# A change to a kernel

A Trainium2 kernel in raw Bass. Each change is traced through the code before it is run; then its result is given, and at the end why.

## The inputs

From the reference program:

~~~python
kernel_name = 'mk_seq_preln_d1_jaxref_r8_f59ed2'
_drawn_inputs = setup_inputs
def setup_inputs(seed: int=0):
    np.random.seed(seed)
    _w = jnp.asarray
    def _L0_attn_setup():
        import jax, jax.numpy as jnp
        import numpy as np
        NUM_HEADS = 16
        def _stablemax3_s(x):
            pos = 1.0 + x * (1.0 + 0.5 * x * (1.0 + x / 3.0))
            neg = 1.0 / (1.0 - x * (1.0 - 0.5 * x * (1.0 - x / 3.0)))
            return jnp.where(x >= 0, pos, neg)
        def stablemax3(logits, axis=-1):
            logits = logits - jnp.max(logits, axis=axis, keepdims=True)
            s = _stablemax3_s(logits)
            return s / jnp.sum(s, axis=axis, keepdims=True)
        key = jax.random.key(seed)
        k1, k2, k3 = jax.random.split(key, 3)
        B, S, D = (2, 256, 128)
        x = jax.random.normal(k1, (B, S, D), dtype=jnp.float32)
        w_qkv = jax.random.normal(k2, (3 * D, D), dtype=jnp.float32) * 0.02
        w_out = jax.random.normal(k3, (D, D), dtype=jnp.float32) * 0.02
        b_out = jnp.zeros((D,), dtype=jnp.float32)
        return {'x': x, 'w_qkv': w_qkv, 'w_out': w_out, 'b_out': b_out}
    _L0_attn_in = _L0_attn_setup()
    def _L0_ffn_setup():
        import jax, jax.numpy as jnp
        import numpy as np
        B, S, D, F, E, K = (4, 256, 128, 512, 4, 2)
        key = jax.random.key(seed)
        k = jax.random.split(key, 6)
        x = jax.random.normal(k[0], (B, S, D), jnp.float32)
        router_w = jax.random.normal(k[1], (D, E), jnp.float32) * D ** (-0.5)
        router_b = jnp.zeros((E,), jnp.float32)
        w1 = jax.random.normal(k[2], (E, D, F), jnp.float32) * 0.02
        w3 = jax.random.normal(k[3], (E, D, F), jnp.float32) * 0.02
        w2 = jax.random.normal(k[4], (E, F, D), jnp.float32) * 0.02
        return {'x': x, 'router_w': router_w, 'router_b': router_b, 'w1': w1, 'w3': w3, 'w2': w2}
    _L0_ffn_in = _L0_ffn_setup()
    _d = {'L0_attn_x': _L0_attn_in['x'], 'L0_attn_w_qkv': _L0_attn_in['w_qkv'], 'L0_attn_w_out': _L0_attn_in['w_out'], 'L0_attn_b_out': _L0_attn_in['b_out'], 'L0_ffn_router_w': _L0_ffn_in['router_w'], 'L0_ffn_router_b': _L0_ffn_in['router_b'], 'L0_ffn_w1': _L0_ffn_in['w1'], 'L0_ffn_w3': _L0_ffn_in['w3'], 'L0_ffn_w2': _L0_ffn_in['w2']}
    _x0 = _d['L0_attn_x']
    _d['L0_attn_x'] = jax.random.normal(jax.random.fold_in(jax.random.key(seed), 1), (32, 256, 128), dtype=_x0.dtype)
    del _x0
    return _d
def setup_inputs(seed=0):
    import zlib
    import numpy as np
    out = dict(_drawn_inputs(seed))
    spreads = {'L0_attn_b_out': (0.0, 0.1), 'L0_ffn_router_b': (0.0, 0.8)}
    factors = {'L0_attn_w_qkv': 8.0,
     'L0_attn_w_out': 8.0,
     'L0_ffn_router_w': 8.0,
     'L0_ffn_w1': 6.373,
     'L0_ffn_w3': 6.343,
     'L0_ffn_w2': 6.352}
    for name, (base, spread) in spreads.items():
        noise = np.random.default_rng([zlib.crc32(name.encode()), seed]).standard_normal(out[name].shape)
        drawn = base * np.exp(spread * noise) if base else spread * noise
        out[name] = jnp.asarray(drawn.astype(out[name].dtype))
    for name, factor in factors.items():
        out[name] = (out[name] * factor).astype(out[name].dtype)
    return out
~~~

## The kernel

This version passes the check below. Parts that the changes do not touch are left out, as marked.

~~~python
import concourse.bass as bass
from concourse import mybir
from contextlib import ExitStack
def attention_then_experts_kernel(nc: bass.Bass, x: bass.AP, w_qkv: bass.AP, w_out: bass.AP, b_out: bass.AP,
                                  router_w: bass.AP, router_b: bass.AP, w1: bass.AP, w3: bass.AP, w2: bass.AP,
                                  out: bass.AP):
    F32 = mybir.dt.float32
    F32R = mybir.dt.float32r
    ALU = mybir.AluOpType
    ACT = mybir.ActivationFunctionType
    AX = mybir.AxisListType
    B, S, D = x.shape
    E, _, F = w1.shape
    H = 16
    HD = D // H
    SCALE = float(HD) ** -0.5
    EPS = 1e-5
    C = S // 128
    G = H // 4
    FB = F // 128
    NB = E * FB
    U = G * C
    TILE = 32
    STEP = 4
    MROW, MSTEP = 3, 16
    UP = NB // 2
    scratch = nc.dram_tensor("qk_scratch", [4, 128, S], F32).ap()
    gate_scratch = nc.dram_tensor("gate_scratch", [128, C * E], F32).ap()
    def row_to_all(ap, n):
        return bass.AP(ap.tensor, ap.offset, [[0, 128], [1, n]])
    ctx = ExitStack()
    with ctx:
        def sb(name, shape, dt=F32):
            return ctx.enter_context(nc.sbuf_tensor(name, shape, dt))
        def sem(name):
            return ctx.enter_context(nc.semaphore(name))
# ... lines 37 to 43 left out
        rw = sb("rw", [128, E])
        b_out_all = sb("b_out_all", [128, D])
        router_b_all = sb("router_b_all", [128, E])
        earlier = sb("earlier", [128, E, E])
        x_in = sb("x_in", [128, C, D])
# ... lines 49 to 55 left out
        v_pad = [sb(f"v_pad{i}", [128, C, H, 48]) for i in range(2)]
# ... lines 57 to 70 left out
        stats = sb("stats", [128, 2 * C, 6])
# ... lines 72 to 82 left out
        xn2_T = sb("xn2_T", [128, S])
# ... lines 84 to 88 left out
        logits = sb("logits", [128, C, E])
# ... lines 90 to 98 left out
        gates = [sb(f"gates{i}", [128, C, E]) for i in range(2)]
        sc = ctx.enter_context(nc.psum_tensor("sc", [128, 2, 4 * S], F32))
        banks = ctx.enter_context(nc.psum_tensor("banks", [128, 3, 2 * S], F32))
        up_b, up_a = banks[:, 0, :], banks[:, 1, :]
        pv = banks[:, 2, :].rearrange("p (a t) -> p a t", a=2)
        spare = banks[:, 1:3, :].rearrange("p a t -> p (a t)")
        misc = ctx.enter_context(nc.psum_tensor("misc", [128, 512], F32))
        b_bank = [banks[:, 2, :] if u in (3, 5, 7) else up_b for u in range(UP)]
        score_buf = [(sc[:, 0, :], sc[:, 1, :], spare)[u % 3] for u in range(U)]
        ld_proj = sem("ld_proj")
        ld_bias = sem("ld_bias")
        ld_ups = sem("ld_ups")
        ld_experts = sem("ld_experts")
        ident_ok = sem("ident_ok")
        consts_ok = sem("consts_ok")
        consts_v = sem("consts_v")
# ... lines 115 to 119 left out
        x_loaded = sem("x_loaded")
# ... lines 121 to 128 left out
        xn_ok = sem("xn_ok")
        xn2_ok = sem("xn2_ok")
        xnT_full = sem("xnT_full")
        xnT_ok = sem("xnT_ok")
# ... lines 133 to 136 left out
        v_full = sem("v_full")
        v_ok = sem("v_ok")
# ... lines 139 to 152 left out
        pv_full = sem("pv_full")
# ... lines 154 to 162 left out
        xn2_out = sem("xn2_out")
        xn2_hi_ok = sem("xn2_hi_ok")
        xn2_lo_ok = sem("xn2_lo_ok")
        lg_full = sem("lg_full")
        lg_ok = sem("lg_ok")
# ... lines 168 to 180 left out
        down_full = sem("down_full")
        acc_ok = sem("acc_ok")
        stored = [sem(f"stored{i}") for i in range(2)]
        STACKED = 16 * 7
        RANK = 2 + E.bit_length() - 1
        GATE = 4
        def no(i, off):
            return 2 * i + off
        def has(i, off):
            return not isinstance(i, int) or 0 <= no(i, off) < B
        def after(eng, s, count):
            if not isinstance(count, int) or count > 0:
                eng.wait_ge(s, count)
        def pair_count(i, off, each):
            return (i + off // 2 + 1) * each
        def over_batches(eng, half_a, half_b):
            for n in range(-2, 4):
                half_a(n // 2, n % 2)
                half_b(n // 2, n % 2)
            with eng.Fori(2, B // 2 - 1) as i:
                for off in range(2):
                    half_a(i, off)
                    half_b(i, off)
            for n in range(B - 2, B + 2):
                half_a(n // 2, n % 2)
                half_b(n // 2, n % 2)
        def blank_stacks(eng, par):
            if par == 0:
                eng.wait_ge(xn_ok, 1)
            eng.memset(q_stack[par][:].bitcast(F32), 0.0).then_inc(blank[par], 1)
            eng.memset(k_stack[par][:].bitcast(F32), 1.0).then_inc(blank[par], 1)
        def stack_rows(stack, r):
            return stack[r::STEP, :, :].bitcast(F32)
        def stack_part(part):
            return scratch[part].rearrange("(g e) t -> e g t", g=G)
        block = ctx.enter_context(nc.Block())
        @block.sync
        def _(sp):
            def other_weights():
                sp.dma_start(poly[:, 4, 0:3 * D].rearrange("p (s d) -> p s d", s=3),
                             w_qkv.rearrange("(s o) d -> o s d", s=3)).then_inc(ld_proj, 16)
                sp.dma_start(poly[:, 4, 3 * D:4 * D], w_out).then_inc(ld_proj, 16)
                sp.dma_start(b_out_all[:], row_to_all(b_out, D)).then_inc(ld_bias, 16)
                sp.dma_start(router_b_all[:], row_to_all(router_b, E)).then_inc(ld_bias, 16)
                sp.dma_start(rw[:], router_w).then_inc(ld_bias, 16)
            def expert_weights():
                sp.dma_start(hid[:, 0:NB // 2, :].rearrange("p (e k) t -> p e (k t)", e=E),
                             w1.rearrange("e d f -> d e f")).then_inc(ld_ups, 16)
                sp.dma_start(hid[:, NB // 2:NB, :].rearrange("p (e k) t -> p e (k t)", e=E),
                             w3.rearrange("e d f -> d e f")).then_inc(ld_ups, 16)
                sp.dma_start(w2_sb[:], w2.rearrange("e (c p) d -> p (e c) d", p=128)).then_inc(ld_experts, 16)
            def value(v):
                if not isinstance(v, int):
                    sp.compute_val(v)
                return v
            def address(offset):
                value(offset)
                value(offset * 4)
                return offset
            def batch_at(t, offset):
                return bass.AP(t.tensor, offset, [[D, 128], [128 * D, C], [1, D]])
            def first_half(i, off):
                n = no(i, off)
                par = (off + 1) % 2
                xn_used, x_from, y_from = value(n + 2), address((n + 2) * S * D), address(n * S * D)
                split, scratch_read, w_used = value(n + 2), value(pair_count(i, off, STACKED)), value(U * n)
                stored_qk, res_used = value(16 * (n + 2)), value(n)
                gates_at, gated_before = value(16 * (n - 1)), value(UP * (n - 2))
                if has(i, off + 2):
                    after(sp, xn_ok, xn_used)
                    sp.dma_start(x_in[:], batch_at(x, x_from)).then_inc(x_loaded, 16)
                if isinstance(i, int) and n == -2:
                    other_weights()
                if has(i, off + 1):
                    after(sp, qk_ok, split)
                    after(sp, stacked[1 - par], scratch_read)
                    sp.dma_start(scratch.rearrange("a p t -> p a t"),
                                 qk_split[:].rearrange("p a t -> p (a t)").rearrange(
                                     "p (a t) -> p a t", t=S).bitcast(F32)).then_inc(qk_stored, 16)
                if has(i, off - 2):
                    sp.wait_ge(gates_out, gates_at)
                    after(sp, gated, gated_before)
                    sp.dma_start(gate_all[:].rearrange("p t c e -> p (t c e)"),
                                 row_to_all(gate_scratch, 128 * C * E)).then_inc(gates_in, 16)
                if has(i, off + 1):
                    after(sp, w_full, w_used)
                    sp.wait_ge(qk_stored, stored_qk)
                    if isinstance(i, int) and 0 <= n + 1 < 2:
                        sp.wait_ge(blank[par], 2)
                    for r, part in enumerate((1, 3, 1)):
                        sp.dma_start(stack_rows(k_stack[par], r), stack_part(part)).then_inc(stacked[par], 16)
                    sp.dma_start(q_stack[par][MROW::MSTEP, :, :].bitcast(F32),
                                 no_maxima[:].unsqueeze(1).to_broadcast([8, G, S])).then_inc(stacked[par], 16)
                    for r, part in enumerate((0, 0, 2)):
                        if isinstance(i, int) and n == -1:
                            continue
                        sp.dma_start(stack_rows(q_stack[par], r), stack_part(part)).then_inc(stacked[par], 16)
                if isinstance(i, int) and n == -1:
                    sp.wait_ge(stacked[0], STACKED)
                    expert_weights()
                if has(i, off):
                    after(sp, xres_ok, res_used)
                    sp.dma_start(x_res[:], batch_at(x, y_from)).then_inc(xr_loaded, 16)
            def second_half(i, off):
                n = no(i, off)
                m_split_at = value(n + 2)
                added, out_at = value(n - 1), address((n - 2) * S * D)
                gates_at, gates_read = value(GATE * n), value(16 * (n - 1))
                if has(i, off + 1):
                    par = (off + 1) % 2
                    sp.wait_ge(m_ok, m_split_at)
                    sp.dma_start(q_stack[par][MROW::MSTEP, :, :].bitcast(F32), m_split[:]).then_inc(m_stacked[par], 16)
                if has(i, off - 2):
                    par = off % 2
                    sp.wait_ge(acc_ok, added)
                    sp.dma_start(batch_at(out, out_at), y_acc[par][:]).then_inc(stored[par], 16)
                if has(i, off - 1):
                    par = (off - 1) % 2
# ... lines 299 to 319 left out
            def gate_hidden(m, u):
                pool.wait_ge(hid_ok, UP * m + u + 1)
                h = hid[:, 2 * u:2 * u + 2, :].rearrange("p k (c t) -> p k c t", c=C)
                by_token = gate_all[:, :, :, 2 * u // FB].rearrange("p t c -> p c t")
                nc.gpsimd.tensor_tensor(h, h, by_token.unsqueeze(1).to_broadcast([128, 2, C, 128]),
                                        ALU.mult).then_inc(gated, 1)
            def low_weights(k, lo, hi):
                pool.wait_ge(w_hi_ok, k + 1)
                nc.gpsimd.tensor_tensor(lo[:].rearrange("p e f -> p (e f)"),
                                        hid[:, NB // 2 * k:NB // 2 * (k + 1), :].rearrange("p n t -> p (n t)"),
                                        hi[:].rearrange("p e f -> p (e f)").bitcast(F32),
                                        ALU.subtract).then_inc(split_ok, 1)
            def first_half(i, off):
                if has(i, off + 1) and not (isinstance(i, int) and no(i, off) == -1):
                    m = no(i, off) + 1
                    pool.wait_ge(qk_out, m)
                    after(pool, qk_stored, 16 * m)
                    nc.gpsimd.tensor_tensor(qk_split[:, 0, :], qk[:], zero[:].to_broadcast([128, 2 * S]),
                                            ALU.add).then_inc(qk_hi_ok, 1)
                    pool.wait_ge(qk_hi_ok, m + 1)
                    nc.gpsimd.tensor_tensor(qk_split[:, 1, :], qk[:], qk_split[:, 0, :].bitcast(F32),
                                            ALU.subtract).then_inc(qk_ok, 1)
                if isinstance(i, int) and no(i, off) == 0:
                    low_weights(0, w1_lo, w1_hi)
                    low_weights(1, w3_lo, w3_hi)
                if has(i, off - 2):
                    m = no(i, off) - 2
                    pool.wait_ge(gates_in, 16 * (m + 1))
                    for u in range(UP - 1):
                        gate_hidden(m, u)
# ... lines 350 to 424 left out
        def _(act):
            def first_half(i, off):
                n = no(i, off)
                if has(i, off - 2):
                    act.preload_act_table_set("silu_and_others")
                def square(u):
                    if not has(i, off):
                        return
                    k = U * n + u
                    act.wait_ge(w_full, k + 1)
                    after(act, poly_ok, k - 1 if u > 1 else k - u)
                    nc.scalar.activation(w_sq[:, u % 2, :], sc[:, u % 2, :], ACT.Square).then_inc(sq_ok, 1)
                def silu(u):
                    if not has(i, off - 2):
                        return
                    k = UP * (n - 2) + u
                    act.wait_ge(a_full, k + 1)
                    after(act, hid_ok, k - 1 if u > 1 else k - u)
                    nc.scalar.activation(silu_a[:, u % 2, :], up_a[:], ACT.Silu).then_inc(silu_ok, 1)
                silu(0)
                if isinstance(i, int) and n == -1:
                    act.wait_ge(qk_stored, 16)
                    act.wait_ge(blank[0], 2)
                    for r, part in enumerate((0, 0, 2)):
                        nc.scalar.dma_start(stack_rows(q_stack[0], r), stack_part(part)).then_inc(stacked[0], 16)
                square(0)
                square(1)
                if has(i, off - 1):
                    act.wait_ge(pv_full, G * n)
                    after(act, oq_full, n - 1)
                    nc.scalar.copy(o_T[:], pv).then_inc(o_ok, 1)
                silu(1)
                square(2)
                silu(2)
                square(3)
                silu(3)
                square(4)
                silu(4)
                square(5)
                if has(i, off - 1):
                    m = n - 1
                    act.wait_ge(attnT_full, m + 1)
                    after(act, res_full, m)
                    nc.scalar.copy(attn_T[:], misc[:, 0:S]).then_inc(attnT_ok, 1)
                silu(5)
                square(6)
                silu(6)
                square(7)
                silu(7)
            def second_half(i, off):
# ... lines 475 to 477 left out
                def log_of(g):
                    act.wait_ge(poly_ok, U * n + C * (g + 1))
                    nc.scalar.activation(poly[:, C * g:C * (g + 1), :], poly[:, C * g:C * (g + 1), :], ACT.Ln,
                                         bias=two[:]).then_inc(ln_ok, 1)
                def weights_of(g):
                    act.wait_ge(ln_ok, G * n + g + 1)
                    nc.scalar.activation(poly[:, C * g:C * (g + 1), :], poly[:, C * g:C * (g + 1), :], ACT.Exp,
                                         scale=-1.0).then_inc(p_ok, 1)
# ... lines 486 to 496 left out
                if isinstance(i, int) and n == -1:
                    act.wait_ge(ld_ups, 16 * 2)
                    for k, hi in ((0, w1_hi), (1, w3_hi)):
                        nc.scalar.copy(hi[:].rearrange("p e f -> p (e f)"),
                                       hid[:, NB // 2 * k:NB // 2 * (k + 1), :].rearrange("p n t -> p (n t)")
                                       ).then_inc(w_hi_ok, 1)
                for g in range(G):
                    if has(i, off) and g < G - 1:
                        log_of(g + 1)
                    if g == G - 1 and has(i, off - 1):
                        m = n - 1
                        act.wait_ge(shift_ok, m + 1)
                        after(act, gates_ok, GATE * m)
                        nc.scalar.activation(exp_l[:], shifted[:], ACT.Exp).then_inc(exp_ok, 1)
                    if has(i, off):
                        weights_of(g)
            act.wait_ge(consts_v, 1)
            over_batches(act, first_half, second_half)
        @block.vector
        def _(dve):
            nc.vector.memset(two[:], 2.0).then_inc(consts_v, 1)
            def projections():
                dve.wait_ge(wT_full, 1)
                by_part = misc[:].rearrange("p (s d) -> p s d", s=4)
                for part, factor in ((0, 1.0), (1, -SCALE), (2, 1.0), (3, 1.0)):
                    nc.vector.tensor_scalar(proj_T[:, part, :], by_part[:, part, :], factor, None,
                                            ALU.mult).then_inc(proj_ok, 1)
            def blank_values(par):
                nc.vector.memset(v_pad[par][:], 0.0).then_inc(consts_v, 1)
                dve.wait_ge(consts_v, 2 + 2 * par)
                nc.vector.memset(v_pad[par][:, :, :, 16 + HD], 1.0).then_inc(consts_v, 1)
            def first_half(i, off):
                n = no(i, off)
                def hidden(u):
                    k = UP * (n - 2) + u
                    dve.wait_ge(b_full, k + 1)
                    dve.wait_ge(silu_ok, k + 1)
                    if u == 0:
                        after(dve, down_full, n - 2)
                    nc.vector.tensor_tensor(hid[:, 2 * u:2 * u + 2, :].rearrange("p a t -> p (a t)"),
                                            silu_a[:, u % 2, :], b_bank[u], ALU.mult).then_inc(hid_ok, 1)
                def polynomial(u):
                    k = U * n + u
                    dve.wait_ge(sq_ok, k + 1)
                    if u % C == 0:
                        after(dve, pv_full, G * (n - 1) + u // C + 1)
                    nc.vector.scalar_tensor_tensor(poly[:, u, :], w_sq[:, u % 2, :], 3.0, sc[:, u % 2, :],
                                                   ALU.add, ALU.mult).then_inc(poly_ok, 1)
                if isinstance(i, int) and n == -1:
                    dve.wait_ge(ld_bias, 16 * 3)
                def values_copied():
                    m, par = n + 1, (off + 1) % 2
                    if isinstance(i, int) and m < 2:
                        dve.wait_ge(consts_v, 3 + 2 * par)
                    dve.wait_ge(v_full, m + 1)
                    after(dve, pv_full, G * (m - 1))
                    nc.vector.tensor_copy(v_pad[par][:, :, :, 16:16 + HD],
                                          misc[:, 0:C * D].rearrange("p (c h d) -> p c h d", c=C, d=HD)).then_inc(v_ok, 1)
                def normalized():
                    m = n - 1
                    by_head = misc[:].rearrange("p (a j b e) -> p a j b e", a=C * G // 2, j=4, e=16)
                    dve.wait_ge(oq_full, m + 1)
                    nc.vector.reciprocal(den_r[:], misc[:].rearrange("p (h e) -> p h e", e=16)[:, :, HD]).then_inc(den_ok, 1)
                    dve.wait_ge(den_ok, m + 1)
                    after(dve, attnT_full, m)
                    den = den_r[:].rearrange("p (a j b) -> p a j b", a=C * G // 2, j=4)
                    for k in range(2):
                        last = nc.vector.tensor_tensor(
                            attn[:].rearrange("p c (a b j d) -> p (c a) j b d", a=2, b=2, j=4)[:, :, :, k, :],
                            by_head[:, :, :, k, 0:HD],
                            den[:, :, :, k].unsqueeze(3).to_broadcast([128, C * G // 2, 4, HD]), ALU.mult)
                    last.then_inc(attn_ok, 1)
                def attention_added():
                    m, par = n - 1, (off - 1) % 2
                    dve.wait_ge(res_full, m + 1)
                    dve.wait_ge(xres_ok, m + 1)
                    after(dve, stored[par], pair_count(i, off - 3, 16))
                    for c in range(C):
                        nc.vector.tensor_tensor(y_acc[par][:, c, :], misc[:, c * D:(c + 1) * D],
                                                x_resb[:, c, :], ALU.add).then_inc(y_ok, 1)
                def input_statistics():
                    dve.wait_ge(x_loaded, 16 * (n + 3))
                    for c in range(C):
                        nc.vector.bn_stats(stats[:, C + c, :], x_in[:, c, :])
                for u in range(U):
                    if u == 0 and has(i, off - 2):
                        hidden(0)
                    if u == 1 and has(i, off + 1):
                        values_copied()
                    if u == 3 and has(i, off + 2):
                        input_statistics()
                    if u == U - 1 and has(i, off - 1):
                        attention_added()
                    if has(i, off):
                        polynomial(u)
                    if 0 < u < U - 2 and has(i, off - 2):
                        hidden(u)
# ... lines 594 to 598 left out
            def second_half(i, off):
                n = no(i, off)
                def router_T():
                    m = n - 1
                    dve.wait_ge(xn2T_full, m + 1)
                    if has(i, off + 2):
                        dve.wait_ge(xnT_full, n + 3)
                    after(dve, xn2_lo_ok, m)
                    after(dve, lg_full, m)
                    nc.vector.tensor_copy(xn2_T[:], misc[:, 0:S]).then_inc(xn2_out, 1)
                def statistics():
                    lo, hi = (0 if has(i, off - 1) else C), (2 * C if has(i, off + 2) else C)
# ... lines 611 to 622 left out
                def scores_max(u):
                    g, h = u // 2, 2 * (u % 2)
                    dve.wait_ge(s_full, U * (n + 1) + u + 1)
                    nc.vector.tensor_reduce(mx[:, :, h:h + 2, g].rearrange("p c h -> p h c"),
                                            score_buf[u].rearrange("p (h c t) -> p h c t", h=2, c=C), AX.X, ALU.min,
                                            negate=True).then_inc(s_used, 1)
                def queries_and_keys_copied():
                    m = n + 2
                    dve.wait_ge(qk_full, m + 1)
                    if isinstance(i, int) and m == 0:
                        nc.vector.tensor_copy(qk_split[:, 0, :], misc[:]).then_inc(qk_hi_ok, 1)
                        dve.wait_ge(qk_hi_ok, 1)
                        nc.vector.tensor_tensor(qk_split[:, 1, :], misc[:], qk_split[:, 0, :].bitcast(F32),
                                                ALU.subtract).then_inc(qk_ok, 1)
                        return
                    after(dve, qk_ok, m)
                    nc.vector.tensor_copy(qk[:], misc[:]).then_inc(qk_out, 1)
                def queries_T():
                    m = n + 2
                    dve.wait_ge(xnT_full, m + 1)
                    after(dve, v_full, m)
                    nc.vector.tensor_copy(xn_T[:], misc[:, S:2 * S]).then_inc(xnT_ok, 1)
                def experts_added():
                    m, par = n - 2, off % 2
                    dve.wait_ge(down_full, m + 1)
                    nc.vector.tensor_tensor(y_acc[par][:], up_b[:, 0:C * D].rearrange("p (c d) -> p c d", c=C), y_acc[par][:], ALU.add).then_inc(acc_ok, 1)
                def biased_logits():
                    m = n - 1
                    dve.wait_ge(lg_full, m + 1)
                    after(dve, gates_ok, GATE * m)
                    for c in range(C):
                        last = nc.vector.tensor_tensor(logits[:, c, :], misc[:, c * E:(c + 1) * E], router_b_all[:],
                                                       ALU.add)
                    last.then_inc(lg_ok, 1)
                def shifted_logits():
                    m = n - 1
                    dve.wait_ge(lg_ok, m + 1)
                    nc.vector.tensor_reduce(top_l[:], logits[:], AX.X, ALU.max).then_inc(top_ok, 1)
                    dve.wait_ge(top_ok, m + 1)
                    after(dve, exp_ok, m)
                    nc.vector.tensor_tensor(shifted[:], logits[:], top_l[:].unsqueeze(2).to_broadcast([128, C, E]),
                                            ALU.subtract).then_inc(shift_ok, 1)
                def split_maxima():
                    m = n + 1
                    dve.wait_ge(s_used, U * (m + 1))
                    after(dve, mT_full, m)
                    nc.vector.tensor_scalar(mx_split[:, :, :, 0, :], mx[:], 1.0, None, ALU.add).then_inc(mx_hi_ok, 1)
                    dve.wait_ge(mx_hi_ok, m + 1)
                    nc.vector.scalar_tensor_tensor(mx_split[:, :, :, 1, :], mx[:], 1.0,
                                                   mx_split[:, :, :, 0, :].bitcast(F32), ALU.add,
                                                   ALU.subtract).then_inc(mx_ok, 1)
                def maxima_out():
                    m = n + 1
                    dve.wait_ge(mT_full, m + 1)
                    after(dve, m_stacked[off % 2], pair_count(i, off, 16))
                    nc.vector.tensor_copy(m_split[:], misc[0:2 * H, 0:S]).then_inc(m_ok, 1)
                def compare():
                    for c in range(C):
                        l_j = logits[:, c, :].unsqueeze(1).to_broadcast([128, E, E])
                        l_i = logits[:, c, :].unsqueeze(2).to_broadcast([128, E, E])
                        nc.vector.tensor_tensor(above[:, c], l_j, l_i, ALU.is_gt)
                        last = nc.vector.tensor_tensor(equal[:, c], l_j, l_i, ALU.is_equal)
                    last.then_inc(compared, 1)
                def gate_step(k):
                    m, par = n - 1, (off - 1) % 2
                    if k == 0:
                        dve.wait_ge(rank_step, RANK * (m + 1))
                        dve.wait_ge(exp_ok, m + 1)
                        op = nc.vector.scalar_tensor_tensor(chosen[:], rank[:], 1.5, exp_l[:], ALU.is_lt, ALU.mult)
                    if k == 1:
                        dve.wait_ge(gates_ok, GATE * m + 1)
                        op = nc.vector.tensor_reduce(chosen_sum[:], chosen[:], AX.X, ALU.add)
                    if k == 2:
                        dve.wait_ge(gates_ok, GATE * m + 2)
                        op = nc.vector.reciprocal(chosen_r[:], chosen_sum[:])
                    if k == 3:
                        dve.wait_ge(gates_ok, GATE * m + 3)
                        after(dve, gates_out, 16 * (m - 1))
                        op = nc.vector.tensor_tensor(gates[par][:], chosen[:],
                                                     chosen_r[:].unsqueeze(2).to_broadcast([128, C, E]), ALU.mult)
                    op.then_inc(gates_ok, 1)
                statistics()
                if isinstance(i, int) and n == -2:
                    projections()
                    dve.wait_ge(rstd_ok, 1)
                    for c in range(C):
                        last = nc.vector.tensor_scalar(xn[:, c, :], x_in[:, c, :], mean_var[:, C + c, 0:1],
                                                       rstd[:, C + c:C + c + 1], ALU.subtract, ALU.mult)
                    last.then_inc(xn_ok, 1)
                    queries_T()
                    blank_values(0)
                    queries_and_keys_copied()
                    blank_values(1)
                    return
                for u in range(U):
                    if u == 6 and has(i, off - 1):
                        router_T()
                    if u == 6 and has(i, off + 2):
                        queries_T()
                    if u == 7 and has(i, off - 1):
                        biased_logits()
                    if has(i, off + 1):
                        scores_max(u)
                if has(i, off + 1):
                    split_maxima()
                if has(i, off - 2):
                    experts_added()
                if has(i, off - 1):
                    shifted_logits()
                if has(i, off + 1):
                    maxima_out()
                if has(i, off - 1):
                    compare()
                if has(i, off + 2):
                    queries_and_keys_copied()
                if has(i, off - 1):
                    for k in range(GATE):
                        gate_step(k)
            dve.wait_ge(consts_ok, 4)
            over_batches(dve, first_half, second_half)
        @block.tensor
        def _(pe):
            pe.wait_ge(ident_ok, 1)
            pe.wait_ge(ld_proj, 16 * 2)
            for s in range(4):
# ... lines 748 to 750 left out
            def exact(dst, lhs, rhs):
                terms = ((0, 0), (0, 1), (1, 0))
                for k, (a, b) in enumerate(terms):
                    last = nc.tensor.matmul(dst, lhs[a], rhs[b], start=(k == 0), stop=(k == len(terms) - 1))
                return last
            def weighted_values(i, off, g):
                n, par = no(i, off), off % 2
                pe.wait_ge(p_ok, G * n + g + 1)
                if g == 0:
                    pe.wait_ge(v_ok, n + 1)
                    after(pe, o_ok, n)
                    if has(i, off - 2):
# ... lines 763 to 766 left out
                for c in range(C):
                    for j in range(4):
                        at = (C * (j % 2) + c) * S
                        last = nc.tensor.matmul(pv[32 * j:32 * j + 32, g // 2, :],
                                                v_pad[par][:, c, 4 * g + j, first:first + 32],
                                                poly[:, 2 * g + j // 2, at:at + S], start=(g % 2 == 0 and c == 0),
                                                stop=(g % 2 == 1 and c == C - 1))
                last.then_inc(pv_full, 1)
            def up(u, dst, hi, lo, full):
                for half in range(2):
                    e, f = divmod(2 * u + half, FB)
                    fs = slice(f * 128, (f + 1) * 128)
                    last = exact(dst[:, half * S:(half + 1) * S], (hi[:, e, fs], lo[:, e, fs]),
                                 (xn2_hi[:], xn2_lo[:]))
                last.then_inc(full, 1)
            def up_a_unit(i, off, u):
                m = no(i, off)
                after(pe, silu_ok, UP * m + u)
                if u == 0:
                    after(pe, acc_ok, m)
                    pe.wait_ge(xn2_lo_ok, m + 1)
                up(u, up_a, w1_hi, w1_lo, a_full)
            def up_b_unit(i, off, u):
                m = no(i, off)
                if u < 3:
                    after(pe, hid_ok, UP * m + u)
                elif u == 3:
                    pe.wait_ge(o_ok, min(m + 2, B) if isinstance(i, int) else m + 2)
                else:
                    pe.wait_ge(hid_ok, UP * m + u - 1)
                if u == 0:
                    after(pe, acc_ok, m)
                up(u, b_bank[u], w3_hi, w3_lo, b_full)
            def distance_of(i, off, g, h, c):
                par, rows = off % 2, slice(TILE * h, TILE * (h + 1))
                at = (C * (h % 2) + c) * S
                return nc.tensor.matmul(sc[:, h // 2, at:at + S], k_stack[par][rows, g, c * 128:(c + 1) * 128],
                                        q_stack[par][rows, g, :], start=True, stop=True)
            def first_distances(i, off):
                m, par = no(i, off), off % 2
                pe.wait_ge(s_used, U * (m + 1))
                pe.wait_ge(m_stacked[par], pair_count(i, off, 16))
                for c in range(C):
                    for h in range(4):
                        op = distance_of(i, off, 0, h, c)
                        if c == C - 1 and h % 2:
                            op.then_inc(w_full, 1)
            def distances(i, off, u):
                m = no(i, off)
                pe.wait_ge(poly_ok, U * m + u - 1)
                for c in range(C):
                    for h in (2 * (u % 2), 2 * (u % 2) + 1):
                        last = distance_of(i, off, u // 2, h, c)
                last.then_inc(w_full, 1)
            def first_half(i, off):
                n = no(i, off)
                def ups(u):
                    if has(i, off - 2):
                        up_a_unit(i, off - 2, u)
                        up_b_unit(i, off - 2, u)
                def distance(u):
                    if has(i, off):
                        distances(i, off, u)
                if has(i, off):
                    first_distances(i, off)
                if has(i, off + 1):
# ... lines 833 to 837 left out
                    for c in range(C):
                        last = nc.tensor.matmul(misc[:, c * D:(c + 1) * D], xn_T[:, c * 128:(c + 1) * 128],
                                                proj_T[:, 2, :], start=True, stop=True)
                    last.then_inc(v_full, 1)
                if isinstance(i, int) and n == 1:
                    weighted_values(i, off - 1, 2)
# ... lines 844 to 848 left out
                if has(i, off - 1):
                    m = n - 1
                    pe.wait_ge(o_ok, m + 1)
                    if has(i, off + 1):
                        pe.wait_ge(v_ok, n + 2)
                    else:
                        pe.wait_ge(lg_ok, m)
                        if has(i, off):
                            pe.wait_ge(m_ok, n + 1)
                    for c in range(C):
                        for a in range(G // 2):
                            at = (c * G // 2 + a) * 128
                            last = nc.tensor.transpose(misc[:, at:at + 128], o_T[:, a, c * 128:(c + 1) * 128], ident[:])
# ... lines 862 to 889 left out
            def second_half(i, off):
# ... lines 891 to 928 left out
                def score(g):
                    if has(i, off + 1):
                        scores(g)
                def router_operand():
                    m = n - 1
                    pe.wait_ge(xn2_ok, m + 1)
                    pe.wait_ge(y_ok, C * (m + 1))
                    for c in range(C):
                        last = nc.tensor.transpose(misc[:, c * 128:(c + 1) * 128], xn2[:, c, :], ident[:])
                    last.then_inc(xn2T_full, 1)
                def queries_operand():
                    m = n + 2
                    pe.wait_ge(xn_ok, m + 1)
                    after(pe, v_ok, m)
                    for c in range(C):
                        last = nc.tensor.transpose(misc[:, S + c * 128:S + (c + 1) * 128], xn[:, c, :], ident[:])
                    last.then_inc(xnT_full, 1)
                def router_logits():
                    m = n - 1
                    pe.wait_ge(xn2_out, m + 1)
                    if has(i, off + 2):
                        pe.wait_ge(xnT_ok, n + 3)
                    for c in range(C):
                        cs = slice(c * 128, (c + 1) * 128)
                        last = nc.tensor.matmul(misc[:, c * E:(c + 1) * E], xn2_T[:, cs], rw[:], start=True, stop=True)
                    last.then_inc(lg_full, 1)
                def maxima_T():
                    pe.wait_ge(mx_ok, n + 2)
                    if has(i, off - 1):
                        pe.wait_ge(lg_ok, n)
                    elif has(i, off + 2):
                        pe.wait_ge(xnT_ok, n + 3)
                    for c in range(C):
                        last = nc.tensor.transpose(misc[0:2 * H, c * 128:(c + 1) * 128],
                                                   mx_split[:, c].rearrange("p h a g -> p (h a g)").bitcast(F32), ident[:])
                    last.then_inc(mT_full, 1)
                def queries_and_keys():
                    m = n + 2
                    pe.wait_ge(xnT_ok, m + 1)
                    if has(i, off + 1):
                        pe.wait_ge(m_ok, n + 2)
                    nc.tensor.matmul(misc[:, 0:S], proj_T[:, 0, :], xn_T[:], start=True, stop=True)
                    nc.tensor.matmul(misc[:, S:2 * S], proj_T[:, 1, :], xn_T[:], start=True,
                                     stop=True).then_inc(qk_full, 1)
                down(0, 0)
                down(0, 1)
# ... lines 975 to 1007 left out
_INS = ['L0_attn_x', 'L0_attn_w_qkv', 'L0_attn_w_out', 'L0_attn_b_out', 'L0_ffn_router_w', 'L0_ffn_router_b',
        'L0_ffn_w1', 'L0_ffn_w3', 'L0_ffn_w2']
_OUTS = [((32, 256, 128), 'float32')]
def kernel(**inputs):
# ... lines 1012 to 1017 left out
    for name in _INS:
        a = _np.ascontiguousarray(inputs[name])
        arrays[f"in_{name}_dram"] = a
        args.append(nc.dram_tensor(f"in_{name}_dram", a.shape, _mybir.dt.from_np(a.dtype), kind="ExternalInput").ap())
    for i, (shape, dtype) in enumerate(_OUTS):
        dt = _mybir.dt.from_np(_np.dtype(dtype))
        args.append(nc.dram_tensor(f"out_{i}_dram", shape, dt, kind="ExternalOutput").ap())
# ... lines 1025 to 1029 left out
~~~

## The check

Each version is built for the chip and then run in the instruction-level simulator with its race detector on. The run must end, and the outputs must be finite and agree with the reference within bounds. A version can fail by a data race, a semaphore race, a deadlock, NaN or inf, wrong values, a read of memory that it has not written, or a refusal by the build. The simulator fills memory that was never written with NaN and refuses most reads of bytes that still belong to an earlier tile.

## Change 1, to the kernel above

~~~diff
--- before.py
+++ after.py
@@ -102,6 +102,7 @@
         up_b, up_a = banks[:, 0, :], banks[:, 1, :]
         pv = banks[:, 2, :].rearrange("p (a t) -> p a t", a=2)
         spare = banks[:, 1:3, :].rearrange("p a t -> p (a t)")
+        router_out = up_b[:, C * D:C * D + C * E].rearrange("p (c e) -> p c e", c=C)
         misc = ctx.enter_context(nc.psum_tensor("misc", [128, 512], F32))
         b_bank = [banks[:, 2, :] if u in (3, 5, 7) else up_b for u in range(UP)]
         score_buf = [(sc[:, 0, :], sc[:, 1, :], spare)[u % 3] for u in range(U)]
@@ -197,11 +198,11 @@
             for n in range(-2, 4):
                 half_a(n // 2, n % 2)
                 half_b(n // 2, n % 2)
-            with eng.Fori(2, B // 2 - 1) as i:
+            with eng.Fori(2, B // 2 - 2) as i:
                 for off in range(2):
                     half_a(i, off)
                     half_b(i, off)
-            for n in range(B - 2, B + 2):
+            for n in range(B - 4, B + 2):
                 half_a(n // 2, n % 2)
                 half_b(n // 2, n % 2)
         def blank_stacks(eng, par):
@@ -242,14 +243,12 @@
             def first_half(i, off):
                 n = no(i, off)
                 par = (off + 1) % 2
-                xn_used, x_from, y_from = value(n + 2), address((n + 2) * S * D), address(n * S * D)
+                y_from = address(n * S * D)
                 split, scratch_read, w_used = value(n + 2), value(pair_count(i, off, STACKED)), value(U * n)
                 stored_qk, res_used = value(16 * (n + 2)), value(n)
                 gates_at, gated_before = value(16 * (n - 1)), value(UP * (n - 2))
-                if has(i, off + 2):
-                    after(sp, xn_ok, xn_used)
-                    sp.dma_start(x_in[:], batch_at(x, x_from)).then_inc(x_loaded, 16)
                 if isinstance(i, int) and n == -2:
+                    sp.dma_start(x_in[:], batch_at(x, 0)).then_inc(x_loaded, 16)
                     other_weights()
                 if has(i, off + 1):
                     after(sp, qk_ok, split)
@@ -286,6 +285,10 @@
                 m_split_at = value(n + 2)
                 added, out_at = value(n - 1), address((n - 2) * S * D)
                 gates_at, gates_read = value(GATE * n), value(16 * (n - 1))
+                xn_used, x_from = value(n + 3), address((n + 3) * S * D)
+                if has(i, off + 3):
+                    sp.wait_ge(xn_ok, xn_used)
+                    sp.dma_start(x_in[:], batch_at(x, x_from)).then_inc(x_loaded, 16)
                 if has(i, off + 1):
                     par = (off + 1) % 2
                     sp.wait_ge(m_ok, m_split_at)
@@ -447,8 +450,18 @@
                     act.wait_ge(blank[0], 2)
                     for r, part in enumerate((0, 0, 2)):
                         nc.scalar.dma_start(stack_rows(q_stack[0], r), stack_part(part)).then_inc(stacked[0], 16)
+                def values_copied():
+                    m, par = n + 1, (off + 1) % 2
+                    if isinstance(i, int) and m < 2:
+                        act.wait_ge(consts_v, 3 + 2 * par)
+                    act.wait_ge(v_full, m + 1)
+                    after(act, pv_full, G * (m - 1))
+                    nc.scalar.copy(v_pad[par][:, :, :, 16:16 + HD],
+                                   misc[:, 0:C * D].rearrange("p (c h d) -> p c h d", c=C, d=HD)).then_inc(v_ok, 1)
                 square(0)
                 square(1)
+                if has(i, off + 1):
+                    values_copied()
                 if has(i, off - 1):
                     act.wait_ge(pv_full, G * n)
                     after(act, oq_full, n - 1)
@@ -525,6 +538,10 @@
                 nc.vector.memset(v_pad[par][:], 0.0).then_inc(consts_v, 1)
                 dve.wait_ge(consts_v, 2 + 2 * par)
                 nc.vector.memset(v_pad[par][:, :, :, 16 + HD], 1.0).then_inc(consts_v, 1)
+            def input_statistics(m):
+                dve.wait_ge(x_loaded, 16 * (m + 1))
+                for c in range(C):
+                    nc.vector.bn_stats(stats[:, C + c, :], x_in[:, c, :])
             def first_half(i, off):
                 n = no(i, off)
                 def hidden(u):
@@ -542,16 +559,10 @@
                         after(dve, pv_full, G * (n - 1) + u // C + 1)
                     nc.vector.scalar_tensor_tensor(poly[:, u, :], w_sq[:, u % 2, :], 3.0, sc[:, u % 2, :],
                                                    ALU.add, ALU.mult).then_inc(poly_ok, 1)
+                if isinstance(i, int) and n == -2:
+                    input_statistics(0)
                 if isinstance(i, int) and n == -1:
                     dve.wait_ge(ld_bias, 16 * 3)
-                def values_copied():
-                    m, par = n + 1, (off + 1) % 2
-                    if isinstance(i, int) and m < 2:
-                        dve.wait_ge(consts_v, 3 + 2 * par)
-                    dve.wait_ge(v_full, m + 1)
-                    after(dve, pv_full, G * (m - 1))
-                    nc.vector.tensor_copy(v_pad[par][:, :, :, 16:16 + HD],
-                                          misc[:, 0:C * D].rearrange("p (c h d) -> p c h d", c=C, d=HD)).then_inc(v_ok, 1)
                 def normalized():
                     m = n - 1
                     by_head = misc[:].rearrange("p (a j b e) -> p a j b e", a=C * G // 2, j=4, e=16)
@@ -574,17 +585,9 @@
                     for c in range(C):
                         nc.vector.tensor_tensor(y_acc[par][:, c, :], misc[:, c * D:(c + 1) * D],
                                                 x_resb[:, c, :], ALU.add).then_inc(y_ok, 1)
-                def input_statistics():
-                    dve.wait_ge(x_loaded, 16 * (n + 3))
-                    for c in range(C):
-                        nc.vector.bn_stats(stats[:, C + c, :], x_in[:, c, :])
                 for u in range(U):
                     if u == 0 and has(i, off - 2):
                         hidden(0)
-                    if u == 1 and has(i, off + 1):
-                        values_copied()
-                    if u == 3 and has(i, off + 2):
-                        input_statistics()
                     if u == U - 1 and has(i, off - 1):
                         attention_added()
                     if has(i, off):
@@ -651,7 +654,7 @@
                     dve.wait_ge(lg_full, m + 1)
                     after(dve, gates_ok, GATE * m)
                     for c in range(C):
-                        last = nc.vector.tensor_tensor(logits[:, c, :], misc[:, c * E:(c + 1) * E], router_b_all[:],
+                        last = nc.vector.tensor_tensor(logits[:, c, :], router_out[:, c, :], router_b_all[:],
                                                        ALU.add)
                     last.then_inc(lg_ok, 1)
                 def shifted_logits():
@@ -713,24 +716,24 @@
                     blank_values(0)
                     queries_and_keys_copied()
                     blank_values(1)
+                    input_statistics(1)
                     return
                 for u in range(U):
                     if u == 6 and has(i, off - 1):
                         router_T()
-                    if u == 6 and has(i, off + 2):
-                        queries_T()
-                    if u == 7 and has(i, off - 1):
-                        biased_logits()
                     if has(i, off + 1):
                         scores_max(u)
                 if has(i, off + 1):
                     split_maxima()
+                if has(i, off - 1):
+                    biased_logits()
+                    shifted_logits()
                 if has(i, off - 2):
                     experts_added()
-                if has(i, off - 1):
-                    shifted_logits()
                 if has(i, off + 1):
                     maxima_out()
+                if has(i, off + 2):
+                    queries_T()
                 if has(i, off - 1):
                     compare()
                 if has(i, off + 2):
@@ -738,6 +741,8 @@
                 if has(i, off - 1):
                     for k in range(GATE):
                         gate_step(k)
+                if has(i, off + 3):
+                    input_statistics(n + 3)
             dve.wait_ge(consts_ok, 4)
             over_batches(dve, first_half, second_half)
         @block.tensor
@@ -796,6 +801,7 @@
                     pe.wait_ge(hid_ok, UP * m + u - 1)
                 if u == 0:
                     after(pe, acc_ok, m)
+                    pe.wait_ge(lg_ok, m + 1)
                 up(u, b_bank[u], w3_hi, w3_lo, b_full)
             def distance_of(i, off, g, h, c):
                 par, rows = off % 2, slice(TILE * h, TILE * (h + 1))
@@ -852,7 +858,7 @@
                     if has(i, off + 1):
                         pe.wait_ge(v_ok, n + 2)
                     else:
-                        pe.wait_ge(lg_ok, m)
+                        pe.wait_ge(xn2_out, m)
                         if has(i, off):
                             pe.wait_ge(m_ok, n + 1)
                     for c in range(C):
@@ -946,18 +952,14 @@
                 def router_logits():
                     m = n - 1
                     pe.wait_ge(xn2_out, m + 1)
-                    if has(i, off + 2):
-                        pe.wait_ge(xnT_ok, n + 3)
                     for c in range(C):
                         cs = slice(c * 128, (c + 1) * 128)
-                        last = nc.tensor.matmul(misc[:, c * E:(c + 1) * E], xn2_T[:, cs], rw[:], start=True, stop=True)
+                        last = nc.tensor.matmul(router_out[:, c, :], xn2_T[:, cs], rw[:], start=True, stop=True)
                     last.then_inc(lg_full, 1)
                 def maxima_T():
                     pe.wait_ge(mx_ok, n + 2)
                     if has(i, off - 1):
-                        pe.wait_ge(lg_ok, n)
-                    elif has(i, off + 2):
-                        pe.wait_ge(xnT_ok, n + 3)
+                        pe.wait_ge(xn2_out, n)
                     for c in range(C):
                         last = nc.tensor.transpose(misc[0:2 * H, c * 128:(c + 1) * 128],
                                                    mx_split[:, c].rearrange("p h a g -> p (h a g)").bitcast(F32), ident[:])
~~~

### Trace

1. Hunks in order, B=32, C=2, E=4, D=128, U=UP=8, G=4.
 - `router_out`: a view of `up_b`, bank 0 of `banks`, columns 256..263.
 - `over_batches`: `Fori(2, 14)`, tail from n=28.
 - SP: the `x_in` load moves to `second_half`, one batch further ahead; batch 0 is loaded at n=-2.
 - ACT gains `values_copied` (`misc` to `v_pad`, increments `v_ok`); DVE loses it.
 - DVE `input_statistics(m)` moves to the end of `second_half`.
 - DVE `biased_logits` reads `router_out`; it and `shifted_logits` follow `split_maxima`; `queries_T` follows `maxima_out`.
 - PE: `up_b_unit` gains a wait on `lg_ok`; the attention transposes and `maxima_T` wait on `xn2_out` in place of `lg_ok`; `router_logits` and `maxima_T` drop `xnT_ok`; the logits go to bank 0.

2. Loop bounds. The prologue covers n=-2..3, the loop i=2..13 covers n=4..27, and the tail covers 28..33. `has` is true for every loop index, so `off + 3` reaches batch 30 at n=27. The old bound ended at n=29 and would have asked for batch 32. In the tail, n=28 loads batch 31 and n=29 stops. No batch is skipped or repeated.

3. Does `x_in` get overwritten too early? At n=-2 SP loads batch 0 (`x_loaded` 16), then in the second half waits `xn_ok` ≥ 1 and loads batch 1. At n=-1 it waits `xn_ok` ≥ 2 and loads batch 2; at n=10 it waits 13 and loads batch 13. `xn_ok` at n+3 means batches 0..n+2 are normalized, and each normalization needs statistics that need its `bn_stats`. The old reads are therefore finished.

4. Counts for `input_statistics`. For batch m it waits `16 * (m + 1)`. Batch 0 runs in `first_half(-2)`, batch 1 before the `return` at n=-2, batch n+3 at the end of half n. `statistics` at n+1 consumes batch n+3, and slots `stats[:, C + c]` are rewritten only after the previous aggregation: `input_statistics` waits `x_loaded`, and SP issues that load after `xn_ok`, which needs that aggregation. The closest write-to-read distance, n=-2, has `input_statistics` directly in front of `statistics`, and previously that trip also had no other printed DVE operation between them. The body of `statistics` is partly left out, so its own waits cannot be quoted; the new spacing is no shorter there.

5. Can the new SP wait on `xn_ok` hang? SP then holds back the `m_stacked` DMA of the same half. `xn` for batch n+2 needs `statistics`, at the start of DVE's second half, and nothing printed makes it need `m_stacked` for n+1. With n ≥ 1, `router_T` already waits `xnT_full` n+3 before `scores_max(6)`, so `xn_ok` n+3 came before `m_ok` n+2 in any case. DVE's last wait, `x_loaded` 16(n+4), is fed by a load SP issues early in the same half. No cycle appears. The Pool's order in that half is left out.

6. ACT `values_copied`. At n=-1, m=0, par 0: `consts_v` ≥ 3, which DVE reaches after `two`, the blank and the ones column. At m=1: ≥ 5, after `blank_values(1)`. For m=2 (n=1) it waits `pv_full` 4; PE issues `weighted_values(i, off - 1, 2)` after the value matmuls, but that needs `p_ok` from an earlier ACT half and `v_ok` 1, not `v_ok` 3. The ACT `o_T` copy immediately afterwards waits the same `G * n`. `square(0)` and `square(1)` precede it and need only `first_distances` plus the earlier polynomials; PE issues those matmuls before the values. No deadlock.

7. The `misc` bank while ACT reads it. The attention transposes wait `v_ok` n+2, and `queries_operand` waits `v_ok` n+2 through `after(pe, v_ok, m)`. DVE's `normalized` needs `oq_full`, after those transposes. Thus neither PE nor DVE shares the bank during the copy. ACT may read PSUM and write SBUF; the destination elements in `v_pad` are `16:24` of each head, inside the blanked area.

8. `queries_T` later. `queries_operand` fills `misc[:, 256:512]`; `maxima_T` then writes `misc[0:32, 0:256]`, other columns. `router_T` has finished by `xn2_out` n, and it waited `xnT_full`. `maxima_out` waits `mT_full`; `queries_T` follows on DVE; `queries_and_keys` waits `xnT_ok`. Removing `xnT_ok` from `router_logits` and `maxima_T` is necessary here, since keeping it would put DVE behind `mT_full` and PE behind `xnT_ok`. At n=-1 and 0 no `router_T` runs and nothing else reads `misc` in between.

9. Tail transposes: n=31 waits `xn2_out` 30 and `m_ok` 32; n=32 waits `xn2_out` 31. The logits no longer occupy `misc`, so these waits cover its last DVE reader.

10. Bank 0 before the logits. Its DVE readers are `hidden` for u=0,1,2,4,6 and `experts_added` of the previous half; both precede `router_T` on DVE, and `router_logits` waits `xn2_out`. The columns 256..263 miss `up_b[:, 0:256]`, so the expert sum's data is not overwritten.

11. Bank 0 after the logits. `up_b_unit` u=0 in half n handles m=n-1 and waits `lg_ok` n; `biased_logits` in half n raises exactly n. At n=1 the first logits give 1, and m=0 waits 1. m=31 waits 32, given at n=32. The up matmuls cannot meet the read.

12. `down` shares bank 0. The Trainium skill's PSUM page says a first matmul clears written bits across the whole 2 KiB bank on the quadrants written. Would `start=True` in `router_logits` cut an open `down` sum, or a later `down` matmul write while DVE reads `router_out`? `down(0, 0)` and `down(0, 1)` open the half, but the body of `down` and the calls after them are left out. If all `down` matmuls precede `router_logits`, no `down` sum is open at its `start=True`, and `lg_full` covers the read of `router_out`, because matmuls complete in program order; if some follow, values or the bank can fail. The printed lines do not decide it. `experts_added` reads data that remains, whatever the bits.

13. `shifted_logits` moved with `biased_logits`: it waits `lg_ok` m+1, `top_ok`, `exp_ok` m; `gates_ok` GATE*m guards `logits` reuse. ACT's exp at g=3 receives `shift_ok` earlier than before. Nothing is lost.

14. Weighing. Every traced count, buffer reuse and order holds. The riskiest access is the logits in bank 0: `pe.wait_ge(lg_ok, m + 1)` closes it against the ups, while the placement relative to `down` stays unseen. A pass is forecast, with lost expert sums or a bank conflict as the remaining danger.

Verdict before the run: it passes the check (chance of passing: 66 in 100).

### Result

The version passed the check. It also gave the right result on a Trainium2 chip.

## Why change 1 passed

A near version failed with a data race:

~~~text
PsumBankConflict: PSUM bank conflict (core 0): DVE READ(banks) and the earlier PE WRITE(banks) both use PSUM bank 4, partitions 0-31, and nothing orders them: the earlier instruction is PE instruction #484 and engine DVE is only synchronized with PE instructions through #474.
Prior Instruction I-4173 :  PE Matmult out=[dt.float32@banks_set+260:[[1536, 128], [1, 4]]] in=[dt.float32@rw_set:[[4, 128], [1, 4]], dt.float32@xn2_T_set+128:[[256, 128], [1, 128]]] start_tensor_calc=True stop_tensor_calc=True tile_size=(128, 128) tile_position=(0, 0)  update:S[lg_full]++1
[cut]
~~~

From that version to this one:

~~~diff
--- before.py
+++ after.py
@@ -726,9 +726,9 @@
                 if has(i, off + 1):
                     split_maxima()
+                if has(i, off - 1):
+                    biased_logits()
+                    shifted_logits()
                 if has(i, off - 2):
                     experts_added()
-                if has(i, off - 1):
-                    biased_logits()
-                    shifted_logits()
                 if has(i, off + 1):
                     maxima_out()
~~~

The tightest place is bank 0 of `banks`. `sc` fills four 2 KiB banks, so this is PSUM bank 4. PE's `router_logits` now writes `router_out` there after waiting only for `xn2_out`, which DVE raises in `router_T` at u == 6. Later in the same half, DVE's `experts_added` reads `up_b[:, 0:C * D]` from that bank, having waited only for `down_full`. Different columns do not help: by the Trainium skill's PSUM page, collisions go by bank and quadrant.

What keeps it right is the place of `biased_logits()` ahead of `experts_added()`. Its `dve.wait_ge(lg_full, m + 1)` makes DVE pass the last logits matmul first, and DVE then reads in queue order.

In the near version `experts_added()` came first. The message names PE #484, a write at `banks_set+260` that reads `rw_set` and raises `lg_full`: the c = 1 matmul, starting at column 260. DVE was synchronized only through #474. The DVE read is not named by id; likely `experts_added`. Before the change the logits lay in `misc`, so this pair did not share a bank.

The trace in hindsight. The pass was forecast without closing the real risk. Step 10 is false: "`experts_added` of the previous half; both precede `router_T` on DVE". The code calls `router_T` at u == 6 and `experts_added` later in the same half, handling m = n-2. So `xn2_out` does not order it before `router_logits`; the `lg_full` wait in the moved `biased_logits` orders it after them, and step 13 saw the move without using it. Step 14 names the `lg_ok` wait, which guards only the later up matmuls.

The counts in steps 2, 3, 5, 6, 9 and 11 hold. Steps 4, 5 and 12 leaned on left-out lines; the pass settles step 12's open `down` question for the simulator, and the correct chip run is consistent with that.

To carry over. When a matmul output moves into a PSUM bank that already holds another result, list every read and write of that bank by another engine in program order, other columns included, and find the wait that puts each before or after the new write; here the place of a call ahead of a reader supplied it.
